# A change to a kernel

A Trainium2 kernel in raw Bass. Each change is traced through the code before it is run; then its result is given, and at the end why.

## The inputs

From the reference program:

~~~python
kernel_name = 'mk_pixart_resid_d4_seqx_r8_c10e00'
~~~

The reference program's inputs, by name, type and shape:

~~~text
x: float32 [64, 64, 128]
ctx_1024: float32 [64, 64, 128]
condB_tau: float32 [64]
fside_BxS2_0: float32 [64, 64]
condB_pt: float32 [64]
_lenS2: int32 [64]
L0_xcond_Wq: float32 [128, 128]
L0_xcond_bq: float32 [128]
L0_xcond_Wk: float32 [128, 128]
L0_xcond_bk: float32 [128]
L0_xcond_Wv: float32 [128, 128]
L0_xcond_bv: float32 [128]
L0_xcond_Wo: float32 [128, 128]
L0_xcond_bo: float32 [128]
L0_ffn_g_info: float32 [12, 2, 128]
L0_ffn_W_qkv: float32 [128, 384]
L0_ffn_W_proj: float32 [128, 128]
L0_ffn_b_proj: float32 [128]
L1_xcond_Wq: float32 [128, 128]
L1_xcond_bq: float32 [128]
L1_xcond_Wk: float32 [128, 128]
L1_xcond_bk: float32 [128]
L1_xcond_Wv: float32 [128, 128]
L1_xcond_bv: float32 [128]
L1_xcond_Wo: float32 [128, 128]
L1_xcond_bo: float32 [128]
L1_ffn_Wg: float32 [128, 8]
L1_ffn_We: float32 [128, 128]
L1_ffn_be: float32 [128]
L2_xcond_W_a: float32 [128, 128]
L2_xcond_W_c: float32 [128, 256]
L2_ffn_gate_w: float32 [128, 8]
L2_ffn_sh_gate: float32 [128, 256]
L2_ffn_sh_up: float32 [128, 256]
L2_ffn_sh_down: float32 [256, 128]
L2_ffn_rt_gate: float32 [8, 128, 256]
L2_ffn_rt_up: float32 [8, 128, 256]
L2_ffn_rt_down: float32 [8, 256, 128]
L3_xcond_Wq: float32 [128, 128]
L3_xcond_bq: float32 [128]
L3_xcond_Wk: float32 [128, 128]
L3_xcond_bk: float32 [128]
L3_xcond_Wv: float32 [128, 128]
L3_xcond_bv: float32 [128]
L3_xcond_Wo: float32 [128, 128]
L3_xcond_bo: float32 [128]
L3_ffn_Wr: float32 [8, 128]
L3_ffn_br: float32 [8]
L3_ffn_W1: float32 [8, 512, 128]
L3_ffn_b1: float32 [8, 512]
L3_ffn_W2: float32 [8, 128, 512]
L3_ffn_b2: float32 [8, 128]
~~~

## The kernel

This version passes the check below. Parts that the changes do not touch are left out, as marked.

~~~python
from contextlib import ExitStack
import numpy as np
import concourse.bass as bass
from concourse import mybir
from concourse.alu_op_type import AluOpType as ALU
ACT = mybir.ActivationFunctionType
AX = mybir.AxisListType
F32 = mybir.dt.float32
BF16 = mybir.dt.bfloat16
I32 = mybir.dt.int32
U32 = mybir.dt.uint32
B, S, D = 64, 64, 128
H, E = 16, 8
G = H // 2
TOK = B * S
TILES = TOK // 128
CHUNK = 512
CHUNKS = TOK // CHUNK
TPC = CHUNK // 128
BPC = CHUNK // S
REG = 5
EPS = 1e-5
NE = 8
# ... lines 24 to 40 left out
def constants():
# ... lines 42 to 45 left out
    parts = {
# ... lines 47 to 49 left out
        "head4": head[:, None] % HPR == np.arange(HPR)[None, :],
        "heads_pad": np.concatenate([np.zeros((128, 112)), head[:, None] == np.arange(H)[None, :], np.zeros((128, 112))], axis=1),
        "heads_rep": head[:, None] == p[None, :] % H,
        "mean_h": (p[:, None] // H == np.arange(CHUNKS)[None, :]) / H,
        "first_w": np.repeat(NE - np.arange(NE), TILES)[None, :] + 0 * p[:, None],
        "not_first": np.tile(np.arange(TILES) > 0, NE)[None, :] + 0 * p[:, None],
        "upto": p[:, None] <= p[None, :],
        "idx_row": np.arange(S)[None, :] + 0 * p[:, None],
        "idx_col": p[:, None] % S,
        "half_f": p[None, :] // S == p[:, None],
        "slot_no": np.arange(SLOTS)[None, :] + 0 * p[:, None],
        "half_head": 0.5 * (head[:, None] == np.arange(H)[None, :]),
        "row_no": 128 * (SLOTS + np.arange(TILES))[None, :] + p[:, None],
        "spare_row": 128 * np.arange(SLOTS)[None, :] + p[:, None],
    }
    return np.concatenate([parts[n] for n, _ in CST], axis=1).astype(np.float32)
def wait_reuse(eng, semaphore, value):
    if not isinstance(value, int) or value > 0:
        eng.wait_ge(semaphore, value)
def pipeline(eng, count, period, lag, step):
    first = -(-max(lag + 1, period) // period)
    for k in range(first * period):
        step(k, k // period, k % period, lambda l, k=k: k - l >= 0)
    with eng.Fori(first, count // period) as turn:
        for u in range(period):
# ... lines 75 to 80 stand in the diff
        def sb(name, shape, dt=F32):
            return ctx.enter_context(nc.sbuf_tensor(name, shape, dt))
        def pb(name, banks):
            return ctx.enter_context(nc.psum_tensor(name, [128, 512 * banks], F32))
        def sem(name):
            return ctx.enter_context(nc.semaphore(name))
        X = sb("X", [128, TILES, D])
        ctxT = sb("ctxT", [128, TOK])
        QT = sb("QT", [128, TILES * (D + 1)])
        rows_of_x = QT[:, :].rearrange("p (t d) -> p t d", d=D + 1)
        KT = sb("KT", [128, TOK])
        VB = sb("VB", [128, B, G, 2, E + 1])
        xd_all = sb("xd", [128, 2, BPC, 2, S])
        xd = [xd_all[:, i] for i in range(2)]
        cst = sb("cst", [128, CST_COLS])
        def const(name, rows=128):
            return cst[0:rows, CST_AT[name]:CST_AT[name] + dict(CST)[name]]
        ident = const("ident")
        v_mask = const("v_mask")
# ... lines 100 to 128 left out
        xts = [work[0][:, CHUNK * (2 + i):CHUNK * (3 + i)] for i in range(2)]
# ... lines 130 to 175 left out
        xt2 = [xd[i][:, 0:4, :, :].rearrange("p b j s -> p (b j s)") for i in range(2)]
# ... lines 177 to 183 left out
        ef = sb("ef", [128, 3, NE])
        slots = sb("slots", [128, SLOTS, NE])
# ... lines 186 to 192 stand in the diff
        xT = [Pr[i][:, 0:128] for i in range(2)]
        sh_h = [kbd, Pt]
# ... lines 195 to 207 left out
        psO = [ps_pt[:, 512 * i:512 * i + 512] for i in range(2)]
        x_loaded = sem("x_loaded")
        ctx_loaded = sem("ctx_loaded")
        w0_loaded = sem("w0_loaded")
        w_loaded = sem("w_loaded")
        side_loaded = sem("side_loaded")
# ... lines 214 to 220 stand in the diff
        ln_step = sem("ln_step")
        rsqrt_ready = sem("rsqrt_ready")
# ... lines 223 to 227 left out
        xt_ready = sem("xt_ready")
        q_proj = sem("q_proj")
        k_proj = sem("k_proj")
        v_proj = sem("v_proj")
        ctx_first = sem("ctx_first")
# ... lines 233 to 239 stand in the diff
        bo_ready = sem("bo_ready")
        scores_ready = sem("scores_ready")
# ... lines 242 to 269 left out
        half_ready = sem("half_ready")
# ... lines 271 to 322 left out
        ones_again = sem("ones_again")
# ... lines 324 to 361 left out
        def _(sp):
            sp.dma_start(ctxT[:, 0:1024], a["ctxT"][:, 0:1024]).then_inc(ctx_first, 16)
            sp.dma_start(cst[:, :], a["cst"]).then_inc(cst_loaded, 16)
            sp.dma_start(tau_b[:, :], a["condB_tau"].rearrange("(o b) -> o b", o=1).broadcast_to([128, B])).then_inc(side_loaded, 16)
# ... lines 366 to 370 left out
            for q in range(1, 4):
                sp.dma_start(ctxT[:, 1024 * q:1024 * q + 1024],
                             a["ctxT"][:, 1024 * q:1024 * q + 1024]).then_inc(ctx_loaded, 16)
            sp.dma_start(bo[:, :, :].rearrange("p l d -> p (l d)"), a["bo"].broadcast_to([128, 4 * D])).then_inc(w_loaded, 16)
# ... lines 375 to 380 left out
            sp.dma_start(be[:, :], a["L1_ffn_be"].broadcast_to([128, D])).then_inc(w1f_loaded, 16)
# ... lines 382 to 384 left out
            for h in range(2):
                sp.dma_start(gcols[64 * h:64 * h + 64, 0, :], a["pt2"][h:h + 1, :].broadcast_to([64, TILES])).then_inc(l2_loaded, 16)
            sp.dma_start(rw[:, 0, :], a["L2_ffn_gate_w"]).then_inc(mw_loaded, 16)
            sp.dma_start(rw[:, 1, :], a["L3_ffn_WrT"]).then_inc(mw_loaded, 16)
            sp.dma_start(rb[:, :], a["L3_ffn_br"].broadcast_to([128, NE])).then_inc(mw_loaded, 16)
            sp.wait_ge(zero_ready, 1)
            for m in range(2):
                sp.dma_start(xs_dram[m].rearrange("(t p) d -> p t d", p=128),
                             xl[0][:, 0:D + 1].unsqueeze(1).broadcast_to([128, SLOTS, D + 1])).then_inc(zeroed, 16)
# ... lines 394 to 408 left out
            for r in range(RG):
                for h in range(3):
                    src = clsb[:, h // 2, :].rearrange("c (p h k) -> c p h k", h=2, k=S)[:, :, h % 2, :]
                    sp.dma_start(class_r[32 * r + h:32 * r + h + 1, :].rearrange("o (c p k) -> o c p k", c=CHUNKS, k=S),
                                 src).then_inc(class_moved, 16)
# ... lines 414 to 424 left out
            def mixture(m):
# ... lines 426 to 455 left out
                def step(k, turn, u, live):
                    wait_reuse(sp, e_xT, (before + 4 * k - 4) if not isinstance(k, int) or k > 1 else 0)
                    sp.dma_start(by_row(xl[u]), groups(xs_dram[m], k)).then_inc(tiles_loaded[u], 16)
                pipeline(sp, tiles // 4, 2, 0, step)
# ... lines 460 to 473 left out
        def _(pool):
            pool.memset(onesr[:, :], 1.0).then_inc(consts_ready, 1)
            pool.memset(ones128[:, :], 1.0).then_inc(consts_ready, 1)
            pool.memset(xl[0][:, 0:D + 1], 0.0).then_inc(zero_ready, 1)
# ... lines 478 to 484 stand in the diff
                pool.wait_ge(q_ready, CHUNKS * (l + 1))
                pool.wait_ge(bo_ready, 1)
                pool.wait_ge(k_ready, CHUNKS * (l + 1))
                for u in range(UNITS):
                    by_head = keys_by_head[u % 2]
                    wait_reuse(pool, scores_ready, wb + u - 1)
                    for h in range(2):
                        at = (u * UNIT + 2 * h) * S
                        pool.tensor_tensor(
                            by_head[:, 2 * h:2 * h + 2, :, :],
                            KT[:, at:at + 2 * S].rearrange("p (b k) -> p b k", k=S).unsqueeze(2).broadcast_to([128, 2, HPR, S]),
                            head4.unsqueeze(1).unsqueeze(3).broadcast_to([128, 2, HPR, S]), ALU.mult).then_inc(staged, 1)
                    t = 2 * u
                    pool.tensor_tensor(X[:, t:t + 2, :], X[:, t:t + 2, :], bo[:, l, :].unsqueeze(1).broadcast_to([128, 2, D]),
                                       ALU.add).then_inc(bo_added, 2)
            pool.memset(neg_class[:, :], 1.0).then_inc(consts_ready, 1)
            pool.wait_ge(consts_ready, CONSTS - 1)
            pool.memset(neg_class[0:1, :], -1.0).then_inc(consts_ready, 1)
            def classes():
                pool.wait_ge(q_ready, 2 * CHUNKS)
                pool.memset(clsb[:, 1, :], -BIG).then_inc(sim_pool, 1)
# ... lines 506 to 512 stand in the diff
                pool.partition_all_reduce(ext[:, 2:4], ext[:, 0:2], CHUNKS, bass.bass_isa.ReduceOp.max).then_inc(sim_pool, 2)
            def registers():
                def step(k, turn, u, live):
                    s, r = u, (u + 1) % 2
                    if live(0):
                        wait_reuse(pool, reg_scores, k - 1)
                        pool.sem_inc(slot_free, 1)
                        pool.tensor_tensor(
                            kbd[s][:, 0:4 * H * REG].rearrange("p (b h q) -> p b h q", b=4, h=H),
                            QT[:, bass.ds(k * 4 * S, 4 * S)].rearrange("p (b s) -> p b s", b=4)[:, :, 0:REG]
                            .unsqueeze(2).broadcast_to([128, 4, H, REG]),
                            heads_pad[:, 112:128].unsqueeze(1).unsqueeze(3).broadcast_to([128, 4, H, REG]),
                            ALU.mult).then_inc(reg_staged, 1)
                    if live(2):
                        wait_reuse(pool, reg_turned, k - 3)
                        pool.wait_ge(reg_rden, k - 1)
                        pool.sem_inc(slot_free, 1)
                        pool.tensor_tensor(
                            th[s][0:H * REG, :].rearrange("p (b j s) -> p b j s", b=4, j=2),
                            Pr[s][0:H * REG, 0:4 * S].rearrange("p (b s) -> p b s", b=4).unsqueeze(2)
                            .broadcast_to([H * REG, 4, 2, S]),
                            reg_den[s][0:H * REG, 1, :].unsqueeze(2).unsqueeze(3).broadcast_to([H * REG, 4, 2, S]),
                            ALU.mult).then_inc(reg_probs, 1)
                pool.wait_ge(sim_step, 10)
                pipeline(pool, REG_STEPS, 2, 2, step)
# ... lines 538 to 549 left out
            rows = QT[:, 0:TOK].rearrange("p (t d) -> p t d", d=D)
            pool.tensor_tensor(rows, rows, gcols[:, 1, :].unsqueeze(2).broadcast_to([128, TILES, D]), ALU.mult).then_inc(gauss_ready, 1)
            def keep_xt(k, turn, u, live):
                wait_reuse(pool, c_in_psum, k - 1)
                pool.wait_ge(xt_ready, CHUNKS * 4 + k + 1)
                pool.sem_inc(slot_free, 1)
                pool.tensor_copy(xt2[u], xts[u][:, :]).then_inc(x2_copied, 1)
            pipeline(pool, CHUNKS, 2, 0, keep_xt)
            def mixture(m):
# ... lines 559 to 561 left out
                def step(k, turn, u, live):
                    pool.wait_ge(xn_ready, TPC * (CHUNKS * ln + k + 1))
                    pool.wait_ge(xn_half, TPC // 2 * (CHUNKS * SHARED_LN.index(ln) + k + 1))
                    pool.sem_inc(slot_free, 1)
                    pool.tensor_copy(QT[:, bass.ds(k * TPC * (D + 1), TPC * (D + 1))].rearrange("p (t d) -> p t d", d=D + 1)[:, :, 0:D],
                                     xn[u][:, :, :]).then_inc(xn_kept, 1)
                pipeline(pool, CHUNKS, 2, 0, step)
# ... lines 569 to 572 left out
                if m == 0:
                    pool.wait_ge(scored, 2)
                    rows = rows_of_x[:, :, 0:D]
                    pool.tensor_tensor(rows, rows, gate[:, 3, :].unsqueeze(2).broadcast_to([128, TILES, D]),
# ... lines 577 to 587 left out
                    pool.indirect_dma_start(ys_dram[:, :], bass.IndirectOffsetOnAxis(to_row[u // 4][:, u % 4:u % 4 + 1], 0),
                                            ys[u // 4][:, 128 * (u % 4):128 * (u % 4) + 128], None).then_inc(rows_out[u // 4], 16)
                pipeline(pool, tiles, 8, 0, put_back)
# ... lines 591 to 597 stand in the diff
        def _(v):
            v.wait_ge(side_loaded, 48)
            v.tensor_scalar(tau_s[:, :], tau_b[:, :], float(E) ** -0.5, None, ALU.mult).then_inc(ln_step, 1)
            v.tensor_scalar(dl[:, 1, :], dl[:, 0, :], float(E) ** -0.5, None, ALU.mult).then_inc(ln_step, 1)
# ... lines 602 to 614 left out
            def windows():
                v.wait_ge(cst_loaded, CST_DMAS * 16)
# ... lines 617 to 665 left out
            def normalise_half(ln, k, u, m=None):
# ... lines 667 to 670 left out
                    wait_reuse(v, xn_kept, CHUNKS * m + k - 1)
                for j in range(TPC // 2, TPC):
# ... lines 673 to 691 stand in the diff
                pipeline(v, CHUNKS, 2, 4 if l == 0 else 0, step)
            def prepare(l, ln, tau):
                def step(k, turn, u, live):
                    if live(0):
                        normalise_half(ln, k, u)
                    if live(1):
                        s = (u + 1) % 2
                        v.wait_ge(xt_in_psum, CHUNKS * ln + k)
                        v.tensor_copy(xts[s][:, :], (psT, psY)[s][:, :]).then_inc(xt_ready, 1)
                    if live(2):
                        c = k - 2
                        r = u
                        v.wait_ge(q_proj, CHUNKS * l + c + 1)
# ... lines 705 to 711 stand in the diff
                                psS[r][:, :].rearrange("p (b s) -> p b s", b=BPC), bqkv[:, l, 0:1],
                                tau_s[:, bass.ds(c * BPC, BPC)].unsqueeze(2).broadcast_to([128, BPC, S]),
                                ALU.add, ALU.mult).then_inc(q_ready, 1)
                v.wait_ge(w_loaded, W_DMAS * 16)
                v.wait_ge(norm_ready, 2 * ln + 2)
                pipeline(v, CHUNKS, 2, 2, step)
            def attention(l):
                wb = units_before[l]
                masked = l == 1
                def scores(u):
# ... lines 722 to 731 left out
                    for t in range(2):
                        g = slice(HPR * t, HPR * t + HPR)
                        v.wait_ge(max_ready, 2 * n + t + 1)
                        v.tensor_tensor(pr[:, t], sc[:, :, g], mx4[:, :, g].unsqueeze(3).broadcast_to([128, RG, HPR, S]),
                                        ALU.subtract).then_inc(shifted, 1)
                def values(u):
# ... lines 738 to 740 left out
                    v.reciprocal(rden[:, :], o[:, :, E]).then_inc(rden_ready, 1)
                    v.wait_ge(rden_ready, n + 1)
                    wait_reuse(v, o_turned, n)
                    v.tensor_tensor(o_rows[:, :].rearrange("p (g d) -> p g d", d=E), o[:, :, 0:E],
                                    rden[:, :].unsqueeze(2).broadcast_to([128, 2 * H, E]), ALU.mult).then_inc(ots_ready, 1)
# ... lines 746 to 771 left out
            def classes():
                v.wait_ge(g_loaded, 16)
                v.wait_ge(cst_loaded, 16 * CST_DMAS)
# ... lines 775 to 812 left out
            def registers():
                rows = slice(0, H * REG)
                kept = xts
                def step(k, turn, u, live):
                    s, r = u, (u + 1) % 2
                    if live(0):
# ... lines 819 to 821 left out
                        v.tensor_reduce(mx[s][rows, 0:4], sc, AX.X, ALU.max).then_inc(reg_max, 1)
# ... lines 823 to 827 left out
                    if live(1):
# ... lines 829 to 833 left out
                        v.reciprocal(reg_den[r][rows, 1, :], reg_den[r][rows, 0, :]).then_inc(reg_rden, 1)
# ... lines 835 to 848 left out
            v.wait_ge(w_loaded, W_DMAS * 16)
# ... lines 850 to 865 left out
            def xt_evac(ln, k, u):
                v.wait_ge(xt_in_psum, CHUNKS * ln + k + 1)
                v.tensor_copy(xts[u][:, :], (psT, psY)[u][:, :]).then_inc(xt_ready, 1)
            def routing(r):
# ... lines 870 to 892 left out
                v.tensor_copy(rt[:, 2, :, :], psO[0][:, 0:256].rearrange("p (e t) -> p e t", e=NE)).then_inc(route_step, 1)
# ... lines 894 to 899 left out
                v.tensor_tensor(flat(3), flat(3), psO[1][:, 0:256], ALU.add).then_inc(route_step, 1)
                v.wait_ge(route_step, n + 9)
            def mixture1():
                norms(3)
                def step(k, turn, u, live):
                    if live(0):
                        normalise_half(3, k, u)
                    if live(1):
                        xt_evac(3, k - 1, (u + 1) % 2)
                    if live(2):
                        r = u
                        v.wait_ge(route_pe, k - 1)
                        for h, ps in enumerate((psS[r], psO[r])):
                            two = ps[:, 0:2 * (NE + D)].rearrange("p (t c) -> p t c", c=NE + D)
                            v.tensor_copy(logit[:, :, bass.ds((k - 2) * TPC + 2 * h, 2)],
                                          two[:, :, 0:NE].rearrange("p t e -> p e t")).then_inc(logit_half, 1)
                            v.tensor_tensor(Yt[:, bass.ds((k - 2) * CHUNK + 256 * h, 256)].rearrange("p (t d) -> p t d", d=D),
                                            two[:, :, NE:], be[:, :].unsqueeze(1).broadcast_to([128, 2, D]),
                                            ALU.add).then_inc(y_kept, 1)
# ... lines 919 to 932 left out
                def update(k, turn, u, live):
                    if live(0):
                        v.wait_ge(y_gated, TPC * (k + 1))
                        xc = X[:, bass.ds(k * TPC, TPC), :].rearrange("p t d -> p (t d)")
                        v.tensor_tensor(xc, Yt[:, bass.ds(k * CHUNK, CHUNK)], xc, ALU.add).then_inc(x_updated, TPC)
# ... lines 938 to 941 left out
            def attention2():
                norms(4)
                def step(k, turn, u, live):
# ... lines 945 to 950 left out
                    if live(0):
# ... lines 952 to 955 left out
                        v.tensor_copy(KT[:, bass.ds(k * CHUNK, CHUNK)], psP[0][:, :]).then_inc(a_ready, 1)
# ... lines 957 to 963 left out
                    if live(2):
# ... lines 965 to 969 left out
                        v.tensor_tensor(cx[s][:, :].rearrange("p (t d) -> p t d", d=D),
                                        psO[0][:, :].rearrange("p (t d) -> p t d", d=D),
                                        den[s][:, 1, :].unsqueeze(2).broadcast_to([128, TPC, D]), ALU.mult).then_inc(cx_ready, 1)
                pipeline(v, CHUNKS, 2, 5, step)
            mixture1()
            def mixture(m):
# ... lines 976 to 978 left out
                def step(k, turn, u, live):
                    if live(0):
                        normalise_half(ln, k, u, m)
                    if live(1):
                        if m == 0:
                            wait_reuse(v, xT_kept, k - 2)
                        xt_evac(ln, k - 1, (u + 1) % 2)
                    if live(2):
                        r = u
                        if m == 0:
                            v.wait_ge(xt_ready, CHUNKS * ln + k - 1)
                            v.tensor_copy(KT[:, bass.ds((k - 2) * CHUNK, CHUNK)], xts[r][:, :]).then_inc(xT_kept, 1)
                        v.wait_ge(route_pe, CHUNKS * (m + 1) + k - 1)
                        src = psO[r][:, 0:NE * TPC].rearrange("p (t e) -> p e t", e=NE)
                        dst = logit[:, :, bass.ds((k - 2) * TPC, TPC)]
                        if m == 0:
                            v.tensor_copy(dst, src).then_inc(logit_ready, 1)
                        else:
                            v.tensor_tensor(dst, src, rb[:, :].unsqueeze(2).broadcast_to([128, NE, TPC]), ALU.add).then_inc(logit_ready, 1)
# ... lines 998 to 1028 left out
                def shared_step(k, turn, u, live):
# ... lines 1030 to 1035 left out
                    if live(1):
                        v.wait_ge(sh_out, k)
                        xc = X[:, bass.ds((k - 1) * TPC, TPC), :].rearrange("p t d -> p (t d)")
                        v.tensor_tensor(xc, psO[(u + 1) % 2][:, :], xc, ALU.add).then_inc(sh_added, 1)
# ... lines 1040 to 1066 left out
                for q in range(4):
                    v.wait_ge(rows_back[q], 16 * (m + 1))
                    for k in range(2 * q, 2 * q + 2):
                        xc = X[:, k * TPC:k * TPC + TPC, :].rearrange("p t d -> p (t d)")
                        v.tensor_tensor(xc, QT[:, k * CHUNK:k * CHUNK + CHUNK], xc, ALU.add).then_inc(x_updated, TPC)
# ... lines 1072 to 1084 left out
        def _(act):
# ... lines 1086 to 1091 left out
            def normalise(ln, k, u):
                wait_reuse(act, xt_in_psum, CHUNKS * ln + k - 1)
                tiles = TPC // 2 if ln in SHARED_LN else TPC
                for j in range(tiles):
                    t = k * TPC + j
# ... lines 1097 to 1130 stand in the diff
                    for t in range(2):
                        half_p = P_s[u % 2][:, 1024 * t:1024 * t + 1024]
                        act.wait_ge(shifted, 2 * (wb + u) + t + 1)
                        act.activation(half_p, half_p, ACT.Exp).then_inc(exp_ready, 1)
                def take_outputs(u):
# ... lines 1136 to 1138 left out
                    act.activation(ots[:, :], psY[:, 256:512], ACT.Copy).then_inc(o_evac, 1)
                def turned(u):
                    n = wb + u
                    wait_reuse(act, pv_ready, n)
                    for c in range(4):
                        act.wait_ge(p_turned, 4 * n + c + 1)
                        act.activation(P_t[:, 512 * c:512 * c + 512], ps_pt[:, 512 * (c % 2):512 * (c % 2) + 512],
                                       ACT.Copy).then_inc(p_evac, 1)
# ... lines 1147 to 1153 left out
            def classes():
                act.wait_ge(q_ready, 2 * CHUNKS)
                for c in range(CHUNKS):
                    wait_reuse(act, sq_summed, c - 1)
                    act.activation(sq[c % 2][:, :], QT[:, CHUNK * c:CHUNK * c + CHUNK], ACT.Square).then_inc(squared, 1)
                act.wait_ge(sim_act, 1)
                act.activation(n2[1][:, :], n2[0][:, :], ACT.Sqrt).then_inc(sim_act, 1)
            def registers():
                rows = slice(0, H * REG)
                def step(k, turn, u, live):
                    s = u
                    if live(0):
                        act.wait_ge(reg_shifted, k + 1)
                        act.activation(Pr[s][rows, 0:4 * S], Pr[s][rows, 0:4 * S], ACT.Exp).then_inc(reg_exp, 1)
                    if live(2):
                        act.wait_ge(reg_turned, k - 1)
                        wait_reuse(act, reg_pv, k - 3)
                        act.activation(Pt[s][:, 0:4 * H * REG], psP[s][:, 0:4 * H * REG], ACT.Copy).then_inc(reg_evac, 1)
                        act.activation(sc2[s][:, :].rearrange("p (g i d) -> p g i d", i=2, d=E),
                                       VB[:, bass.ds((k - 2) * 4, 4), :, :, 0:E].rearrange("p b g i d -> p (b g) i d"),
                                       ACT.Copy).then_inc(reg_values, 1)
# ... lines 1175 to 1192 left out
            def mixture1():
                rstds(3)
                def step(k, turn, u, live):
                    normalise(3, k, u)
# ... lines 1197 to 1201 left out
                def gated(k, turn, u, live):
                    for t in range(TPC):
                        row = Yt[:, bass.ds((k * TPC + t) * D, D)]
                        act.activation(row, row, ACT.Copy, scale=gate[:, 1, bass.ds(k * TPC + t, 1)]).then_inc(y_gated, 1)
                pipeline(act, CHUNKS, 2, 0, gated)
            def attention2():
                rstds(4)
                def step(k, turn, u, live):
                    s, r = u, (u + 1) % 2
                    if live(4):
                        act.wait_ge(cx_turned, k - 3)
                        wait_reuse(act, c_in_psum, k - 5)
                        act.activation(cxT[s][:, :], psP[1][:, :], ACT.Copy).then_inc(cxT_ready, 1)
                    if live(3):
                        act.wait_ge(at_turned, k - 2)
                        wait_reuse(act, cx_in_psum, k - 4)
                        act.activation(at2[r][:, :], psO[1][:, :], ACT.Copy).then_inc(at_ready, 1)
                    if live(2):
                        act.wait_ge(nmx_ready, k - 1)
                        wait_reuse(act, at_turned, k - 3)
                        wait_reuse(act, rd2_ready, k - 3)
                        for t in range(TPC):
                            act.activation(sc2[s][:, 128 * t:128 * t + 128], psS[0][:, 128 * t:128 * t + 128], ACT.Exp,
                                           bias=nmx[s][:, t:t + 1], accum_out=den[s][:, 0, t:t + 1]).then_inc(e2_ready, 1)
                    if live(0):
                        normalise(4, k, u)
                    if live(4):
                        act.wait_ge(c_in_psum, k - 3)
                        wait_reuse(act, x_updated, TILES * 4 + TPC * (k - 5))
                        act.activation(th[s][:, :], psS[1][:, :], ACT.Tanh).then_inc(th_ready, 1)
                pipeline(act, CHUNKS, 2, 4, step)
            mixture1()
            def mixture(m):
                ln, F, tiles, before = MOE[m]
                rstds(ln)
                def step(k, turn, u, live):
                    wait_reuse(act, xn_kept, CHUNKS * m + k - 1)
                    normalise(ln, k, u)
# ... lines 1240 to 1249 left out
                def expert_step(k, turn, u, live):
# ... lines 1251 to 1260 left out
                    if live(3):
# ... lines 1262 to 1265 left out
                        act.activation(ys[us // 4][:, 128 * (us % 4):128 * (us % 4) + 128], psO[(s + 1) % 2][:, 0:128],
                                       ACT.Copy).then_inc(e_y, 1)
                if m == 0:
                    act.wait_ge(sh_out, CHUNKS)
                pipeline(act, tiles, 8, 3, expert_step)
# ... lines 1271 to 1278 left out
        def _(pe):
# ... lines 1280 to 1283 left out
                    pe.wait_ge(xn_half, TPC // 2 * (CHUNKS * SHARED_LN.index(ln) + k + 1))
            def project_kv(l, c, src, slot):
# ... lines 1286 to 1304 stand in the diff
                    s = u % 2
                    if live(0):
                        normalised(ln, k)
                        wait_reuse(pe, xt_ready, CHUNKS * ln + k - 1)
                        for j in range(TPC):
                            mm = pe.transpose((psT, psY)[s][:, 128 * j:128 * j + 128], xn[u][:, j, :], ident)
                        mm.then_inc(xt_in_psum, 1)
                    if live(1):
                        c = k - 1
                        r = (s + 1) % 2
                        pe.wait_ge(xt_ready, CHUNKS * ln + k)
                        wait_reuse(pe, q_ready, CHUNKS * l + k - 2)
                        pe.matmul(psS[r][:, :], w[:, 0, :], xts[r][:, :], start=True, stop=True).then_inc(q_proj, 1)
                        if not cross:
                            project_kv(l, c, xts[r][:, :], r)
                pipeline(pe, CHUNKS, 2, 1, step)
            def attention(l):
# ... lines 1322 to 1328 stand in the diff
                def scores(u):
                    n = wb + u
                    pe.wait_ge(staged, 2 * (n + 1))
                    wait_reuse(pe, shifted, 2 * n)
                    for r in range(RG):
                        rows = slice(32 * r, 32 * r + (3 if masked else 6))
                        row = (class_r if masked else delta_r)[rows, 2 * S * u:2 * S * u + 2 * S]
                        row = row.rearrange("o (p k) -> o p k", k=S).unsqueeze(2)
                        bank = ps_sc[:, 512 * r:512 * r + 512].rearrange("p (t i k) -> p t i k", t=2, i=HPR)
                        if masked:
                            for t in range(2):
                                pe.matmul(bank[:, t], class_l[rows, 128 * (2 * u + t):128 * (2 * u + t) + 128],
                                          row[:, t].broadcast_to([3, HPR, S]), start=(t == 0), stop=False, skip_group_check=True)
                        else:
                            pe.matmul(bank, add_l[rows, :], row.broadcast_to([6, 2, HPR, S]), start=True, stop=False,
                                      skip_group_check=True)
                    for t in range(2):
                        for b in range(2):
                            at = (UNIT * u + 2 * t + b) * S
                            for r in range(RG):
                                rows = slice(32 * r, 32 * r + 32)
                                mm = pe.matmul(ps_sc[64 * b:64 * b + 64, 512 * r + 256 * t:512 * r + 256 * t + 256],
                                               QT[rows, at:at + S], keys_by_head[u % 2][rows, 2 * t + b, :, :],
# ... lines 1352 to 1410 left out
            def turn_x(ln, k, u):
                normalised(ln, k)
                wait_reuse(pe, xt_ready, CHUNKS * ln + k - 1)
# ... lines 1414 to 1416 left out
            def ranks(r):
                pe.wait_ge(route_step, ROUTE_STEPS * r + 5)
                cols = oh[:, :, :].rearrange("p e t -> p (e t)")
                pe.matmul(psO[0][:, 0:256], ones128[:, :], cols, start=True, stop=True).then_inc(rank_ready, 1)
                pe.matmul(psO[1][:, 0:256], upto, cols, start=True, stop=True).then_inc(rank_ready, 1)
            def mixture1():
                pe.wait_ge(w1f_loaded, 48)
                def step(k, turn, u, live):
                    if live(0):
                        turn_x(3, k, u)
                    if live(1):
                        r = (u + 1) % 2
                        pe.wait_ge(xt_ready, CHUNKS * 3 + k)
                        wait_reuse(pe, y_kept, 2 * (k - 2))
                        for j in range(TPC):
                            mm = pe.matmul((psS[r], psO[r])[j // 2][:, (NE + D) * (j % 2):(NE + D) * (j % 2 + 1)],
                                           xts[r][:, 128 * j:128 * j + 128], w1f[:, :], start=True, stop=True)
                        mm.then_inc(route_pe, 1)
                pipeline(pe, CHUNKS, 2, 1, step)
                ranks(0)
            def attention2():
                pe.wait_ge(l2_loaded, 80)
                pe.wait_ge(win_rows, 32)
                pe.wait_ge(half_ready, 1)
                pe.wait_ge(gauss_ready, 2)
                def step(k, turn, u, live):
# ... lines 1443 to 1455 left out
                    if live(1):
                        pe.wait_ge(xt_ready, CHUNKS * 4 + k)
# ... lines 1458 to 1464 left out
                    if live(0):
                        turn_x(4, k, u)
                        wait_reuse(pe, a_ready, k)
                        pe.matmul(psP[0][:, :], wa[:, 0, :], ctxT[:, bass.ds(k * CHUNK, CHUNK)], start=True, stop=True).then_inc(a_in_psum, 1)
# ... lines 1469 to 1485 left out
            def mixture(m):
                ln, F, tiles, before = MOE[m]
                pe.wait_ge(mw_loaded, 48)
                def step(k, turn, u, live):
                    if live(0):
                        turn_x(ln, k, u)
                    if live(1):
                        r = (u + 1) % 2
                        pe.wait_ge(xt_ready, CHUNKS * ln + k)
                        wait_reuse(pe, logit_ready, CHUNKS * m + k - 2)
                        for j in range(TPC):
                            mm = pe.matmul(psO[r][:, NE * j:NE * j + NE], xts[r][:, 128 * j:128 * j + 128], rw[:, m, :],
                                           start=True, stop=True)
                        mm.then_inc(route_pe, 1)
# ... lines 1500 to 1531 left out
                def expert_step(k, turn, u, live):
# ... lines 1533 to 1556 left out
                    if live(3):
# ... lines 1558 to 1560 left out
                        for j in range(F // 128):
                            mm = pe.matmul(psO[r][:, 0:128], hT[r][:, 128 * j:128 * j + 128],
                                           wv[:, bass.ds(e_back * F + (w_out_at + 128 * j), 128)], start=(j == 0),
                                           stop=(m == 0 and j == F // 128 - 1))
                        if m == 1:
                            mm = pe.matmul(psO[r][:, 0:128], onesr[:, :], b2r[:, bass.ds(e_back * D, D)], start=False, stop=True)
                        mm.then_inc(e_out, 1)
                pipeline(pe, tiles, 8, 3, expert_step)
            def classes():
# ... lines 1570 to 1573 left out
                for c in range(CHUNKS):
                    mm = pe.matmul(psS[1][:, :], guide_pad[:, 112 - H * c:240 - H * c], QT[:, CHUNK * c:CHUNK * c + CHUNK],
# ... lines 1576 to 1583 left out
                pe.wait_ge(sim_step, 4)
                pe.matmul(psP[0][0:CHUNKS, :], mean_h, n2[4][:, :], start=True, stop=True).then_inc(sim_pe, 1)
                pe.wait_ge(cls_rows, 32)
# ... lines 1587 to 1593 stand in the diff
                        pe.wait_ge(reg_staged, k + 1)
                        wait_reuse(pe, reg_shifted, k - 1)
                        pe.matmul(psS[s][rows, 0:4 * S], neg_class[:, :], maskR[0:2, bass.ds(k * 4 * S, 4 * S)],
                                  start=True, stop=False)
                        for b in range(4):
                            mm = pe.matmul(psS[s][rows, S * b:S * b + S], kbd[s][:, cols * b:cols * b + cols],
                                           KT[:, bass.ds(k * 4 * S + S * b, S)], start=False, stop=(b == 3))
                        mm.then_inc(reg_scores, 1)
                    if live(2):
                        pe.wait_ge(reg_probs, k - 1)
                        wait_reuse(pe, reg_evac, k - 3)
                        for b in range(4):
                            mm = pe.transpose(psP[s][:, cols * b:cols * b + cols], th[s][rows, 128 * b:128 * b + 128],
                                              ident[rows, 0:cols])
                        mm.then_inc(reg_turned, 1)
                    if live(3):
                        pe.wait_ge(reg_evac, k - 2)
                        pe.wait_ge(reg_values, k - 2)
                        wait_reuse(pe, reg_masked, k - 4)
                        for b in range(4):
                            mm = pe.matmul(psO[r][:, cols * b:cols * b + cols], sc2[r][:, 128 * b:128 * b + 128],
                                           Pt[r][:, cols * b:cols * b + cols], start=True, stop=True)
                        mm.then_inc(reg_pv, 1)
                pipeline(pe, REG_STEPS, 2, 3, step)
                pe.wait_ge(reg_kept, REG_STEPS)
            keys(0)
            pe.wait_ge(w_loaded, W_DMAS * 16)
            for l in range(4):
                mm = pe.matmul(psY[:, D * l:D * l + D], bqkv[:, l, 2:3].broadcast_to([128, 128]), W[l][:, 3, :],
                               start=True, stop=True)
            mm.then_inc(bias_through, 1)
            pe.wait_ge(cst_loaded, CST_DMAS * 16)
            pe.wait_ge(consts_ready, CONSTS)
# ... lines 1627 to 1638 left out
            attention2()
            mixture(0)
            pe.wait_ge(e_y, SLOTS)
# ... lines 1642 to 1648 stand in the diff
def kernel(**inputs):
    import concourse.bacc as bacc
    from concourse.bass_utils import run_bass_kernel_spmd
    i = {k: np.asarray(v) for k, v in inputs.items()}
    arrays = {"x": i["x"], "ctxT": np.ascontiguousarray(i["ctx_1024"].reshape(TOK, D).T),
              "condB_tau": i["condB_tau"], "fside_BxS2_0": i["fside_BxS2_0"]}
    weights = [np.stack([i[f"{n}_W{c}"].T for c in "qkvo"]) for n in LAYERS]
# ... lines 1656 to 1661 stand in the diff
    arrays["bqkv"] = np.ascontiguousarray(np.stack(biases).reshape(16, D).T)
    arrays["bo"] = np.stack(biases)[:, 3].reshape(1, 4 * D)
    arrays["g_first"] = np.ascontiguousarray(i["L0_ffn_g_info"][0, 0].reshape(D, 1))
    arrays["cst"] = constants()
    arrays["ctx_1024"] = i["ctx_1024"]
    arrays["L1_ffn_Wg"], arrays["L1_ffn_We"], arrays["L1_ffn_be"] = i["L1_ffn_Wg"], i["L1_ffn_We"], i["L1_ffn_be"].reshape(1, D)
    wc = i["L2_xcond_W_c"].T
    arrays["L2_W"] = np.stack([np.ascontiguousarray(i["L2_xcond_W_a"].T), wc[0:D], wc[D:2 * D]])
    arrays["pt2"] = np.ascontiguousarray(i["condB_pt"].reshape(TILES, 2).T)
    arrays["condB_pt"] = np.ascontiguousarray(i["condB_pt"].reshape(TILES, 2).T).reshape(B, 1)
    arrays["lenS2"] = np.ascontiguousarray(i["_lenS2"].reshape(TILES, 2).T).reshape(B, 1)
    for n in ("gate_w", "sh_gate", "sh_up", "sh_down", "rt_gate", "rt_up", "rt_down"):
        arrays["L2_ffn_" + n] = i["L2_ffn_" + n]
    arrays["L3_ffn_WrT"] = np.ascontiguousarray(i["L3_ffn_Wr"].T)
    arrays["L3_ffn_br"] = i["L3_ffn_br"].reshape(1, NE)
    arrays["L3_ffn_W1T"] = np.ascontiguousarray(i["L3_ffn_W1"].transpose(0, 2, 1))
    arrays["L3_ffn_W2T"] = np.ascontiguousarray(i["L3_ffn_W2"].transpose(0, 2, 1))
    arrays["L3_ffn_b1"] = i["L3_ffn_b1"].reshape(64, 64)
    arrays["L3_ffn_b2"] = i["L3_ffn_b2"].reshape(64, 16)
# ... lines 1681 to 1683 left out
    out = nc.dram_tensor("out", (B, S, D), F32, kind="ExternalOutput").ap()
# ... lines 1685 to 1687 left out
~~~

## The check

Each version is built for the chip and then run in the instruction-level simulator with its race detector on. The run must end, and the outputs must be finite and agree with the reference within bounds. A version can fail by a data race, a semaphore race, a deadlock, NaN or inf, wrong values, a read of memory that it has not written, or a refusal by the build. The simulator fills memory that was never written with NaN and refuses most reads of bytes that still belong to an earlier tile. The race detector takes semaphore waits and drains, with what follows from them, as order. Queue order serves between TensorE's matmuls and transposes, except in the row-tile case below; on another engine it does not order a compute instruction's write after an earlier compute instruction's read, whatever the distance. It also counts as data races, when nothing orders them, two engines on one PSUM bank and 32-partition quadrant, reads included; two matmuls from different row tiles of one tiling mode into one bank and quadrant; and two Pool instructions in which different Q7 cores both read or both write the same 16 partitions, the cores being counted from each operand's start partition. A wait on an engine's compute instruction covers its earlier compute instructions. Most reads of SBUF or PSUM bytes last written under another tensor's name are refused, padding included.

## Change 1, to the kernel above

~~~diff
--- before.py
+++ after.py
@@ -75,6 +75,9 @@
             step(turn * period + u, turn, u, lambda l: True)
     for k in range(count, count + lag):
         step(k, k // period, k % period, lambda l, k=k: k - l < count)
+def unrolled(count, lag, step):
+    for k in range(count + lag):
+        step(k, k // 2, k % 2, lambda l, k=k: 0 <= k - l < count)
 def build(nc, a, out):
     ctx = ExitStack()
     with ctx:
@@ -186,7 +189,7 @@
         slotf = sb("slotf", [128, SLOTS])
         slot_e = sb("slot_e", [128, SLOTS], I32)
         wv = VB[:, :, :, :, :].rearrange("p b g i d -> p (b g i d)")
-        v_ones = VB[:, :, :, :, E].rearrange("p b g i -> p (b g) i")
+        v_groups = VB[:, :, :, :, :].rearrange("p b g i d -> p (b g) i d")
         ys = xts
         by_row = lambda x: x[:, :].rearrange("p (t d) -> p t d", d=D + 1)
         to_row = [sb(f"to_row{i}", [128, TPC], U32) for i in range(2)]
@@ -214,7 +217,7 @@
         rows_moved = sem("rows_moved")
         consts_ready = sem("consts_ready")
         cst_loaded = sem("cst_loaded")
-        CST_DMAS, CONSTS, W_DMAS = 1, 6, 4
+        CST_DMAS, CONSTS, W_DMAS = 1, 9, 4
         ROUTE_STEPS = 9
         delta_split = sem("delta_split")
         stats_ready = sem("stats_ready")
@@ -233,7 +236,7 @@
         q_ready = sem("q_ready")
         k_ready = sem("k_ready")
         v_ready = sem("v_ready")
-        doubled = sem("doubled")
+        v_upper = sem("v_upper")
         staged = sem("staged")
         bo_added = sem("bo_added")
         bias_through = sem("bias_through")
@@ -478,7 +481,13 @@
             pool.wait_ge(cst_loaded, CST_DMAS * 16)
             pool.tensor_copy(half[:, :], half_f).then_inc(half_ready, 1)
             pool.tensor_copy(add_l[:, :], const("add_left")).then_inc(consts_ready, 1)
-            pool.tensor_copy(v_ones, v_mask[:, 0:16:E].unsqueeze(1).broadcast_to([128, B * G, 2])).then_inc(consts_ready, 1)
+            pool.wait_ge(half_ready, 1)
+            for i in range(2):
+                rows = slice(64 * i, 64 * i + 64)
+                pool.wait_ge(consts_ready, 3 + 2 * i)
+                pool.memset(v_groups[rows, :, 1 - i, :], 0.0).then_inc(consts_ready, 1)
+                pool.memset(v_groups[rows, :, i, E], 1.0).then_inc(consts_ready, 1)
+            pool.wait_ge(consts_ready, 7)
             def attention(l):
                 wb = units_before[l]
                 pool.wait_ge(w_loaded, W_DMAS * 16)
@@ -506,7 +515,6 @@
                 pool.wait_ge(sim_pool, 1)
                 pool.memset(by_batch(clsb[:, 1, :])[:, :, 0:REG], 0.0).then_inc(sim_pool, 1)
                 pool.memset(clsb[:, 3:5, :], 0.0).then_inc(sim_pool, 1)
-                pool.wait_ge(v_proj, 2 * CHUNKS * 2)
                 pool.memset(xd_all[:, :, :, :, :].rearrange("p i b j s -> p (i b j s)"), TWO_ONES).then_inc(sim_pool, 1)
                 pool.wait_ge(sim_pool, 4)
                 pool.wait_ge(sim_step, 6)
@@ -591,7 +599,13 @@
             mixture(0)
             pool.wait_ge(e_hidden, MOE[0][2])
             pool.wait_ge(e_out, MOE[0][2])
-            pool.tensor_copy(v_ones, v_mask[:, 0:16:E].unsqueeze(1).broadcast_to([128, B * G, 2])).then_inc(ones_again, 1)
+            for i in range(2):
+                rows = slice(64 * i, 64 * i + 64)
+                if i == 1:
+                    pool.wait_ge(ones_again, 2)
+                pool.memset(v_groups[rows, :, 1 - i, :], 0.0).then_inc(ones_again, 1)
+                pool.memset(v_groups[rows, :, i, E], 1.0).then_inc(ones_again, 1)
+            pool.wait_ge(ones_again, 4)
             attention(3)
             mixture(1)
         @block.vector
@@ -673,19 +687,15 @@
                     t = k * TPC + j
                     v.tensor_scalar(xn[u][:, j, :], X[:, bass.ds(t, 1), :].rearrange("p o d -> p (o d)"),
                                     rstd[:, bass.ds(t, 1)], nmr[:, bass.ds(t, 1)], ALU.mult, ALU.add).then_inc(xn_half, 1)
-            def take_values(l, c):
-                for h in range(2):
-                    v.wait_ge(v_proj, 2 * (CHUNKS * l + c) + 1 + h)
-                    v.tensor_tensor(
-                        VB[:, bass.ds(c * BPC + 4 * h, 4), :, :, 0:E].rearrange("p b g i d -> p (b g) i d"),
-                        psO[h].rearrange("p (g i d) -> p g i d", i=2, d=E),
-                        v_mask.rearrange("p (i d) -> p i d", d=E).unsqueeze(1).broadcast_to([128, 4 * G, 2, E]),
-                        ALU.mult).then_inc(v_ready, 1)
+            def take_values(l, c, slot):
+                v.wait_ge(v_proj, CHUNKS * l + c + 1)
+                v.tensor_copy(v_groups[0:64, bass.ds(c * CHUNKS * G, CHUNKS * G), 0, 0:E],
+                              psO[slot][0:64, :].rearrange("p (g d) -> p g d", d=E)).then_inc(v_ready, 1)
             def keys(l):
                 v.wait_ge(cst_loaded, CST_DMAS * 16)
                 def step(k, turn, u, live):
                     if live(0):
-                        take_values(l, k)
+                        take_values(l, k, u)
                     if l == 0 and live(4):
                         for t in range(TPC):
                             tile_stats(0, (k - 4) * TPC + t)
@@ -705,7 +715,7 @@
                         if tau is None:
                             v.tensor_scalar(QT[:, bass.ds(c * CHUNK, CHUNK)], psS[r][:, :], bqkv[:, l, 0:1],
                                             float(E) ** -0.5, ALU.add, ALU.mult).then_inc(q_ready, 1)
-                            take_values(l, c)
+                            take_values(l, c, r)
                         else:
                             v.scalar_tensor_tensor(
                                 QT[:, bass.ds(c * CHUNK, CHUNK)].rearrange("p (b s) -> p b s", b=BPC),
@@ -1097,34 +1107,27 @@
                     act.activation(xn[u][:, j, :], X[:, bass.ds(t, 1), :].rearrange("p o d -> p (o d)"),
                                    ACT.Identity, bias=nmr[:, bass.ds(t, 1)],
                                    scale=rstd[:, bass.ds(t, 1)]).then_inc(xn_ready, TPC // tiles)
-            def double(l, c, src, slot):
-                wait_reuse(act, v_proj, 2 * (CHUNKS * l + c - 1))
-                act.activation(xd[slot][:, :, :, :], src.rearrange("p (b s) -> p b s", b=BPC).unsqueeze(2)
-                               .broadcast_to([128, BPC, 2, S]), ACT.Copy).then_inc(doubled, 1)
             def take_keys(l, c, slot):
                 act.wait_ge(k_proj, CHUNKS * l + c + 1)
                 act.activation(KT[:, bass.ds(c * CHUNK, CHUNK)], psP[slot][:, :], ACT.Identity,
                                bias=bqkv[:, l, 1:2]).then_inc(k_ready, 1)
+            def take_upper_values(l, c, slot):
+                act.wait_ge(v_proj, CHUNKS * l + c + 1)
+                act.activation(v_groups[64:128, bass.ds(c * CHUNKS * G, CHUNKS * G), 1, 0:E],
+                               psO[slot][64:128, :].rearrange("p (g d) -> p g d", d=E), ACT.Copy).then_inc(v_upper, 1)
             def keys(l):
                 def step(k, turn, u, live):
-                    if live(0):
-                        if l == 0:
-                            act.wait_ge(ctx_first if isinstance(k, int) and k < 2 else ctx_loaded,
-                                        16 if isinstance(k, int) and k < 2 else 48)
-                        double(l, k, ctxT[:, bass.ds(k * CHUNK, CHUNK)], u)
-                    if live(1):
-                        take_keys(l, k - 1, (u + 1) % 2)
-                pipeline(act, CHUNKS, 2, 1, step)
+                    take_keys(l, k, u)
+                    take_upper_values(l, k, u)
+                pipeline(act, CHUNKS, 2, 0, step)
             def prepare(l, ln, cross):
                 def step(k, turn, u, live):
                     if live(0):
                         normalise(ln, k, u)
-                    if live(1) and not cross:
-                        r = (u + 1) % 2
-                        act.wait_ge(xt_ready, CHUNKS * ln + k)
-                        double(l, k - 1, xts[r][:, :], r)
-                        take_keys(l, k - 1, r)
-                pipeline(act, CHUNKS, 2, 1, step)
+                    if live(2) and not cross:
+                        take_keys(l, k - 2, u)
+                        take_upper_values(l, k - 2, u)
+                pipeline(act, CHUNKS, 2, 2, step)
             def attention(l):
                 wb = units_before[l]
                 def exponentials(u):
@@ -1286,19 +1289,19 @@
                 w = W[l]
                 wait_reuse(pe, k_ready, CHUNKS * l + c - 1)
                 pe.matmul(psP[slot][:, :], w[:, 1, :], src, start=True, stop=True).then_inc(k_proj, 1)
-                pe.wait_ge(doubled, CHUNKS * l + c + 1)
-                for h in range(2):
-                    wait_reuse(pe, v_ready, 2 * (CHUNKS * l + c) - 1 + h)
-                    for j in range(4):
-                        mm = pe.matmul(psO[h][:, 128 * j:128 * j + 128],
-                                       xd[slot][:, 4 * h + j, :, :].rearrange("p j s -> p (j s)"),
-                                       w[:, 2, :], start=True, stop=True)
-                    mm.then_inc(v_proj, 1)
+                wait_reuse(pe, v_ready, CHUNKS * l + c - 1)
+                wait_reuse(pe, v_upper, CHUNKS * l + c - 1)
+                for b in range(BPC):
+                    for i in range(2):
+                        mm = pe.matmul(psO[slot][64 * i:64 * i + 64, 64 * b:64 * b + 64], src[:, S * b:S * b + S],
+                                       w[:, 2, 64 * i:64 * i + 64], start=True, stop=True)
+                mm.then_inc(v_proj, 1)
             def keys(l):
                 def step(k, turn, u, live):
-                    pe.wait_ge(doubled, CHUNKS * l + k + 1)
-                    project_kv(l, k, ctxT[:, bass.ds(k * CHUNK, CHUNK)], u)
-                pipeline(pe, CHUNKS, 2, 0, step)
+                    if l == 0:
+                        pe.wait_ge(ctx_first if k < 2 else ctx_loaded, 16 if k < 2 else 48)
+                    project_kv(l, k, ctxT[:, k * CHUNK:k * CHUNK + CHUNK], u)
+                unrolled(CHUNKS, 0, step)
             def prepare(l, ln, cross):
                 w = W[l]
                 def step(k, turn, u, live):
@@ -1322,7 +1325,8 @@
                 wb = units_before[l]
                 masked = l == 1
                 w = W[l]
-                pe.wait_ge(v_ready, 2 * CHUNKS * (l + 1))
+                pe.wait_ge(v_ready, CHUNKS * (l + 1))
+                pe.wait_ge(v_upper, CHUNKS * (l + 1))
                 pe.wait_ge(q_ready, CHUNKS * (l + 1))
                 if masked:
                     pe.wait_ge(class_moved, 16 * CLASS_ROWS)
@@ -1587,7 +1591,8 @@
                 pe.wait_ge(sim_step, 8)
             def registers():
                 rows, cols = slice(0, H * REG), H * REG
-                pe.wait_ge(v_ready, 2 * CHUNKS * 2)
+                pe.wait_ge(v_ready, CHUNKS * 2)
+                pe.wait_ge(v_upper, CHUNKS * 2)
                 def step(k, turn, u, live):
                     s, r = u, (u + 1) % 2
                     if live(0):
@@ -1642,7 +1647,7 @@
             pe.wait_ge(e_hT, SLOTS)
             keys(3)
             prepare(3, 6, True)
-            pe.wait_ge(ones_again, 1)
+            pe.wait_ge(ones_again, 4)
             attention(3)
             mixture(1)
 LAYERS = ("L0_xcond", "L1_xcond", "L3_xcond")
@@ -1656,6 +1661,9 @@
     biases = [np.stack([i[f"{n}_b{c}"] for c in "qkvo"]) for n in LAYERS]
     qkv = i["L0_ffn_W_qkv"]
     weights.insert(1, np.stack([qkv[:, 0:D], qkv[:, D:2 * D], qkv[:, 2 * D:3 * D], i["L0_ffn_W_proj"]]))
+    by_parity = np.arange(D).reshape(G, 2, E).transpose(1, 0, 2).reshape(D)
+    for w in weights:
+        w[2] = w[2][:, by_parity]
     zero = np.zeros(D, np.float32)
     biases.insert(1, np.stack([zero, zero, zero, i["L0_ffn_b_proj"]]))
     arrays["W"] = np.stack(weights)
~~~

### Trace

1. The diff, in order.
 - `unrolled` is new: a Python loop with `k//2` and `k%2`.
 - `v_ones` becomes `v_groups`, a `[p, (b g), i, d]` view of VB.
 - CONSTS goes 6→9. Semaphore `doubled` becomes `v_upper`.
 - Pool: one masked copy becomes four memsets on VB halves, at the start and again after mixture(0) (`ones_again` 4).
 - Pool classes: the `v_proj` wait before the xd memset goes.
 - Vector: `take_values` copies psO[slot] partitions 0-63. ACT: `double` goes, and `take_upper_values` copies partitions 64-127.
 - ACT `keys` has lag 0 and `prepare` lag 2.
 - PE: values are projected by 16 matmuls of 64x64 into one bank; `keys` is unrolled and waits on ctx itself.
 - v_ready and v_proj count 8 per layer.
 - Host: the V weight columns are permuted.

2. Values. `by_parity` puts original column 16g+8i+d at 64i+8g+d. The matmul writes `psO[slot][64*i:64*i+64, 64*b:64*b+64]` from `src[:, S*b:S*b+S]` and `w[:, 2, 64*i:64*i+64]`. So partition 64i+s, column 64b+8g+d holds V of key s, head 2g+i. The copy takes `(g d)` as 64 groups of 8. CHUNKS*G = 64 equals BPC*G, so chunk c starts at group 64c: 0, 64, ..., 448. Lower rows go to i=0, upper rows to i=1, which are the elements the old mask kept. The value bias goes through `W[l][:, 3, :]` and bqkv, neither permuted. Values agree.

3. Coverage of VB. Rows 0-63: i=1 all nine elements zero, i=0 element E one, i=0 elements 0-7 copied. Rows 64-127 mirror this. Every byte attention reads is written, under the name VB, wv being a view of it too. After mixture(0) the same four regions are rewritten. No NaN is left.

4. Constant counts. onesr 1, ones128 2, add_l 3; the i=0 memsets wait 3 and give 5; the i=1 memsets wait 5 and give 7; `pool.wait_ge(consts_ready, 7)`; neg_class 8, CONSTS-1 = 8 waited, then 9. PE waits for 9 before attention(0). The second set: 2, wait 2, 4, wait 4, and PE waits 4. Both close.

5. Could memsets starting at partition 64 clash between Q7 cores? Counted from the start partition, cores 0-3 write partitions 64-127, which earlier full-height Pool instructions served with cores 4-7. The waits for half_ready 1, then 3 and 5, cover all earlier Pool compute; in the later place `pool.wait_ge(ones_again, 2)` does. Following instructions stand behind 7 and 4. The two i=1 memsets use the same cores on the same partitions.

6. PSUM. Vector reads quadrants 0-1 and ACT quadrants 2-3 of one bank, at possibly the same time. The Trainium skill's PSUM page says different quadrants of one bank run clean. PE refills psO[slot] behind both `v_ready` and `v_upper` >= 8l+c-1. For c=2, l=0 that is 1, so chunk 0 has left slot 0; c=5 needs 4, chunk 3 out; c=7 needs 6, chunk 5 out. For l=1, c=0 it is 7, chunk 6 out. All 16 matmuls have K=128, so there is one row tile; the two column tiles name different quadrants. start=True clears bits only, and no group accumulates, so the repeated clear is harmless. Shapes (M=64, N=64, fp32 out at partition 0 or 64) are legal.

7. What did the removed `doubled` wait carry? First, ctx: PE now waits ctx_first 16 for k=0,1 (columns 0-1023) and ctx_loaded 48 for k>=2, the full sum of three DMAs. Second, ACT's progress before PE's projections. In keys(2), psP and psO were last used by attention(1): PE waited `exp_ready`, which ACT gives behind `shifted`, and `p_evac` for every unit. In keys(3), PE waits e_y SLOTS and e_hT SLOTS. In prepare(1), ps_pt is evacuated by p_evac; PE's wait before its PV matmuls is in left-out lines, though those matmuls use P_t. The w0_loaded wait is also in a left-out line.

8. ACT writes VB after its own earlier reads (`reg_values`). Queue order is not enough there. In keys(2), ACT waits v_proj >= 17, and PE issued that after `pe.wait_ge(reg_values, k - 2)` up to the last step. Ordered. Layer readers on PE precede the same v_proj. In keys(3), v_proj >= 25 comes behind all expert matmuls reading wv, and the Pool memsets wait e_out; their elements are disjoint from both copies, so these need no mutual order.

9. Readers. PE attention waits v_ready and v_upper 8(l+1); registers wait 16 of each. ACT's own read of VB follows reg_turned, which PE gave after those waits and after consts_ready 9, so the Pool zeros are ordered too.

10. xts in prepare(1). Vector at step k writes the slot of chunk k-1, previously chunk k-3. It waits `xt_in_psum` 8ln+k, PE step k-1; PE's projections of c=k-3 were issued in step k-2 and are covered. ACT no longer reads xts.

11. Deadlock in prepare(1). ACT step k: normalise k, then chunk k-2 (slot u, right parity). At k=2, ACT waits k_proj for c=0, PE step 1; PE step 1 needs xn 1 (ACT step 1, done) and xt_ready of chunk 0 (Vector step 1). Vector step 1 needs PE step 0 only. At k=5, ACT needs c=3, PE step 4, which needs k_ready and v_upper for c<=1, ACT step 3, and v_ready for c<=1, Vector step 3. Tail k=8,9 handles c=6,7. No cycle. In keys, chunk k needs only chunk k-2 out.

12. The removed xd wait. Its printed readers in layers 0-1 were PE's doubled matmuls, now gone; `pool.wait_ge(q_ready, 2 * CHUNKS)` still precedes. The following all-reduce waits sim_step 6, which Vector gives after take_values of layer 1, so the rest of the old order persists.

13. Weighing. No fault found. The riskiest access is the ACT copy of the upper quadrants into VB beside Vector's copy and PE's refill; `wait_reuse(pe, v_upper, CHUNKS * l + c - 1)` and the quadrant split close it. Residual risk sits in left-out lines that may have leaned on `doubled`. The forecast is a pass.

Verdict before the run: it passes the check (chance of passing: 84 in 100).

### Result

The version passed the check. It also gave the right result on a Trainium2 chip.

## Why change 1 passed

A near version failed with a data race:

~~~text
RaceCondition: Serialization hazard (Pool instruction with Q7 core 4 writing SBUF partitions 64-79 then Pool instruction with Q7 core 0 writing SBUF partitions 64-79): the earlier instruction is Pool instruction #9 and engine Pool is only synchronized with Pool instructions through #4 when the current instruction issues; two Q7 cores both reading, or both writing, the same 16 SBUF partitions at the same time can corrupt data and hang the Pool engine (seen on trn2 hardware). Make the Pool engine wait for the earlier instruction's completion before it issues the current one.
Earlier instruction:
[cut]
~~~

From that version to this one:

~~~diff
--- before.py
+++ after.py
@@ -482,8 +482,11 @@
             pool.tensor_copy(half[:, :], half_f).then_inc(half_ready, 1)
             pool.tensor_copy(add_l[:, :], const("add_left")).then_inc(consts_ready, 1)
+            pool.wait_ge(half_ready, 1)
             for i in range(2):
                 rows = slice(64 * i, 64 * i + 64)
+                pool.wait_ge(consts_ready, 3 + 2 * i)
                 pool.memset(v_groups[rows, :, 1 - i, :], 0.0).then_inc(consts_ready, 1)
                 pool.memset(v_groups[rows, :, i, E], 1.0).then_inc(consts_ready, 1)
+            pool.wait_ge(consts_ready, 7)
             def attention(l):
                 wb = units_before[l]
@@ -599,6 +602,9 @@
             for i in range(2):
                 rows = slice(64 * i, 64 * i + 64)
+                if i == 1:
+                    pool.wait_ge(ones_again, 2)
                 pool.memset(v_groups[rows, :, 1 - i, :], 0.0).then_inc(ones_again, 1)
                 pool.memset(v_groups[rows, :, i, E], 1.0).then_inc(ones_again, 1)
+            pool.wait_ge(ones_again, 4)
             attention(3)
             mixture(1)
~~~

The weak place is the pair of `i = 1` memsets. Cores are counted from the operand's start partition, so for a slice starting at 64 core 0 writes partitions 64-79. A Pool instruction starting at partition 0 and reaching there serves them with core 4. Pool's queue does not order the two cores, as the GPSIMD page says of consecutive Pool instructions.

At the first site `pool.wait_ge(consts_ready, 3 + 2 * i)` gives 5 before the `i = 1` memsets. That is `onesr`, `ones128`, `add_l` and two `i = 0` memsets. With `pool.wait_ge(half_ready, 1)`, all earlier Pool work is complete. `pool.wait_ge(consts_ready, 7)` then protects later full-height instructions. `pool.wait_ge(ones_again, 2)` and `pool.wait_ge(ones_again, 4)` do the same after `mixture(0)`.

The near version lacked these waits. Its message has core 4 and then core 0 writing partitions 64-79, with Pool synchronized only through #4 while the earlier instruction is #9. The pair is not named; likely a full-height write such as the `add_l` copy, then the first `i = 1` memset. The tensors need not overlap: the rule, stated by the message, concerns two cores on the same 16 partitions. The replaced `v_ones` copy started at partition 0, so this mismatch did not arise. The second site without its waits was not reported by that run.

The trace in hindsight. The forecast was right. Step 5 decided it: it asked about cores 0-3 writing partitions 64-127 and closed the question with the waits for 3 and 5, `ones_again` 2, and the trailing 7 and 4. Step 4's counts recompute: 3, 5, 7, 8, 9. Step 7 rested on left-out lines for `w0_loaded` and the PV wait. Step 8 assumed where `keys(2)` is called, and step 12 placed `sim_step` 6 after layer 1's value copies; those lines are left out too. The simulator pass settles those doubts for the checker, and the right result on the chip agrees.

To carry over. When a full-height Pool instruction is split into ones starting at another partition, recount the Q7 cores from each start, and look for a completion wait both before and after the shifted instructions, even where they touch different tensors.
